# A change to a kernel

A Trainium2 kernel in raw Bass. Each change is traced through the code before it is run; then its result is given, and at the end why.

## The inputs

The reference program's inputs, by name, type and shape:

~~~text
x: float32 [64, 64, 256]
ctx_2048: float32 [64, 64, 256]
mask_BxS2_bk0: bool [64, 64]
L0_xattn_Wq: float32 [64, 64]
L0_xattn_bq: float32 [64]
L0_xattn_Wk: float32 [64, 64]
L0_xattn_bk: float32 [64]
L0_xattn_Wv: float32 [64, 64]
L0_xattn_bv: float32 [64]
L0_xattn_Wo: float32 [64, 64]
L0_xattn_bo: float32 [64]
L0_ffn_gate_w: float32 [1024, 256]
L0_ffn_gate_b: float32 [1024]
L0_ffn_val_w: float32 [1024, 256]
L0_ffn_val_b: float32 [1024]
L0_ffn_out_w: float32 [256, 1024]
L0_ffn_out_b: float32 [256]
L1_ffn_w_gate_up: float32 [2048, 256]
L1_ffn_w_proj: float32 [256, 1024]
~~~

## The kernel

This version passes the check below. Parts that the changes do not touch are left out, as marked.

~~~python
from contextlib import ExitStack
import numpy as np
import concourse.bass as bass
from concourse import mybir
F32 = mybir.dt.float32
F16 = mybir.dt.float16
BF16 = mybir.dt.bfloat16
U8 = mybir.dt.uint8
ALU = mybir.AluOpType
ACT = mybir.ActivationFunctionType
AX = mybir.AxisListType
NS, CH, T = 64, 64, 256
PAIRS = NS // 2
P = 2 * CH
HEADS, HC = 8, 8
NH = 2 * HEADS
NG = NH // 4
HID = 4 * T
NK = T // 128
MSCALE = 64.0
ROUND = 12582912.0
EPS_LN = 1e-5
EPS_RMS = float(np.finfo(np.float32).eps)
PARTS = {**{k: NH for k in ("S", "mx", "T", "E")}, "pv": NG,
         **{k: 2 for k in ("proj", "u", "Bg", "Bv", "gB", "vB", "tB", "uB", "hB", "Cg", "Cu", "th", "aC", "hC", "sq",
                           "hn", "hT", "hh", "hl", "Cd", "hr", "hq")}}
INNER = {"xnP": 1, "xnB": 1, "xnD": 1, "xnC": 1, "rsP": 1, "rsB": 1, "rsC": 1, "rsD": 1, "sxB": 1,
         "rot": 1, "sx": 1, "ms": 3, "rs": 1}
DEEP = 3
SET_POOL = 2 * DEEP + 8
ORDER = {
    "pe": """Bg0:-5 Bd:-6 proj1:1 T6:-2 T7:-2 S13:-1 Bg1:-5 pv0:-2 S14:-1 T8:-2 S15:-1 T9:-2 x3T:-7 y:-4 Bv1:-5 pv1:-2
           T10:-2 S0:0 S1:0 T11:-2 Cg0:-7 mxp:-1 Cg1:-7 T12:-2 S2:0 T13:-2 S3:0 Cu0:-7 Cu1:-7 pv2:-2 T14:-2 S4:0
           T15:-2 xcT:-6 v:1 S5:0 T0:-1 S6:0 sc:-6 pv3:-2 hT0:-7 hT1:-7 S7:0 T1:-1 T2:-1 S8:0 pT:-6 Cd0:-7 S9:0
           Cd1:-7 T3:-1 S10:0 ro:-6 proj0:2 T4:-1 S11:0 xqT:-4 hqT:-5 S12:0 T5:-1 Bv0:-4""",
    "dve": """mx11:-1 mvC:-7 mvP:2 rc:-3 vB0:-5 gB0:-5 x2:-6 mx12:-1 mx13:-1 bsD:-6 gB1:-5 mvD:-6 mx14:-1 mx15:-1 xl:-7
           x1:-4 vB1:-5 bsB:-4 mx0:0 mx1:0 hB0:-5 aC0:-7 mvB:-4 mx2:0 aC1:-7 hC0:-7 hC1:-7 mx3:0 hB1:-5 mx4:0 amH:-5
           msk:-6 mx5:0 wx:-6 sx:-5 mx6:0 amB:-4 hl0:-7 mx7:0 hl1:-7 rs:-6 mx8:0 sxB:-4 mx9:0 x4:-7 mx10:0 bsP:3
           x3:-6 r1:2 bsC:-6""",
    "act": """E4:-2 E5:-2 pc:1 E6:-2 E7:-2 tB0:-5 E8:-2 xh:-7 E9:-2 tB1:-5 E10:-2 E11:-2 th0:-7 mxc:-1 u0:-2 th1:-7
           E12:-2 E13:-2 sq0:-7 sq1:-7 E14:-2 xcTc:-6 E15:-2 E0:-1 hn0:-7 hn1:-7 u1:-2 hh0:-7 pD:-6 hh1:-7 hr0:-5
           hr1:-5 pTc:-6 E1:-1 hi:1 vst:1 xr:-4 E2:-1 xq:-4 E3:-1 xqTc:-4 hqTc:-5""",
    "pool": """rsC:-7 xnC:-7 om:-4 xb:-5 uB0:-5 r2:1 rsD:-6 xnD:-6 rsP:2 uB1:-5 xnP:2 rsB:-4 ms:-7 xnB:-4 rot:1 hq0:-5
           hq1:-5 lo:1""",
    "sp": """xP:3 st:-8 sg:-2 or:-3 cB:-5 kq:1 ov:-2 xA:-2 md:0 cP:3 d1:-2""",
}
BANKS = ("Bd pv0 Cu1 hT0 Cd0 xqT",
         "proj1 y Cg1 v hqT",
         "Bg0 Bg1 Bv1 mxp Cu0 xcT sc hT1 ro",
         "x3T Cg0 pv2 pT proj0 Bv0")
BANK = {name: bank for bank, names in enumerate(BANKS) for name in names.split()}
READER = {"proj0": "r1", "proj1": "pc", "v": "vst", "mxp": "mxc", "pv0": "u0", "pv2": "u1", "y": "x1", "xqT": "xqTc",
          "Bg0": "gB0", "Bg1": "gB1", "Bv0": "vB0", "Bv1": "vB1", "hqT": "hqTc", "Bd": "x2", "xcT": "xcTc", "sc": "msk",
          "pT": "pTc", "ro": "x3", "x3T": "xl", "Cg0": "aC0", "Cg1": "aC1", "Cu0": "hC0", "Cu1": "hC1", "hT0": "hl0",
          "hT1": "hl1", "Cd0": "x4"}
def parse(order):
    steps = []
    for word in order.split():
        name, shift = word.split(":")
        steps.append((name, kind_of(name), part_of(name), int(shift)))
    return steps
def kind_of(name):
    kind = name.rstrip("0123456789")
    return kind if kind in PARTS else name
def part_of(name):
    return int(name[len(kind_of(name)):] or 0)
STEPS = {engine: parse(order) for engine, order in ORDER.items()}
SHIFTS = {name: shift for steps in STEPS.values() for name, _, _, shift in steps}
FIRST, LAST = -max(SHIFTS.values()), PAIRS - 1 - min(SHIFTS.values())
def runs(it, shift):
    return not isinstance(it, int) or 0 <= it + shift < PAIRS
def turn_before(bank, it, name=None):
    turns = [n for n, _, _, _ in STEPS["pe"] if n in BANK and BANK[n] == bank]
    at = turns.index(name) if name else 0
    for back in range(1, 8 * len(turns)):
        before = turns[(at - back) % len(turns)]
        then = it - (back > at) * ((back - at - 1) // len(turns) + 1)
        if runs(then, SHIFTS[before]):
            reader = READER[before]
            return kind_of(reader), then + SHIFTS[before], part_of(reader)
    return None
def need(eng, sem, value):
    if isinstance(value, int) and value <= 0:
        return
    eng.wait_ge(sem, value)
START = -SHIFTS["bsP"]
LAYER0_AT, TURN_AT = START + 3, START + 3
def over_iterations(eng, body, prepare=None):
    for it in range(FIRST, LAST + 1):
        if prepare:
            prepare(it)
        body(it)
def build(nc, x, ctx, mask, w_small, biases, gate_wT, gate_b, val_wT, val_b, out_wT, out_b,
          gu_w, p_w, c_tab, c_row, out):
    with ExitStack() as stack:
        def sb(name, shape, dt=F32):
            return stack.enter_context(nc.sbuf_tensor(name, shape, dt))
        def sem(name):
            return stack.enter_context(nc.semaphore(name))
        psS = stack.enter_context(nc.psum_tensor("psS", [P, 2, 512], F32))
        psT = stack.enter_context(nc.psum_tensor("psT", [P, 2, 512], F32))
        psW = stack.enter_context(nc.psum_tensor("psW", [P, 4, 512], F32))
        tab = sb("tab", [P, 2 * T + P])
        cosT, sinT, ident = tab[:, 0:T], tab[:, T:2 * T], tab[:, 2 * T:2 * T + P]
        identb = sb("identb", [P, P], BF16)
        wsm = sb("wsm", [P, 6, P])
        wqk, wv, wo = wsm[:, 0:4, :], wsm[:, 4, :], wsm[:, 5, :]
# ... lines 108 to 122 left out
        WB = 2 * HID
# ... lines 124 to 127 left out
        gsc = sb("gsc", [P, WB // 64], BF16)
        xP, cP, xnP = sb("xP", [P, T]), sb("cP", [P, T]), sb("xnP", [P, T])
        stP, mvP, rsP = sb("stP", [P, 6]), sb("mvP", [P, 2]), sb("rsP", [P, 2])
        r1, r2, r3, rot = (sb(n, [P, 2, T]) for n in ("r1", "r2", "r3", "rot"))
        pc = sb("pc", [P, 2 * T])
        hl = sb("hl", [P, 4, T], F16)
        KQ = [sb(f"KQ{i}", [P, 2, NG, T], F16) for i in range(DEEP)]
        vst = [sb(f"vst{i}", [P, NK, NH, 32]) for i in range(DEEP)]
        mx = sb("mx", [P, 2, NK, NH])
        mxs = sb("mxs", [NH, T], F16)
# ... lines 138 to 142 left out
        rden_d = nc.dram_tensor("rden_d", (4, NG * T), F32, kind="Internal").ap()
        xA, x1 = sb("xA", [P, T]), sb("x1", [P, T])
        stB, mvB, rsB = sb("stB", [P, 6]), sb("mvB", [P, 2]), sb("rsB", [P, 2])
        xnB, xrB = sb("xnB", [P, T]), sb("xrB", [P, T])
        xqB, xqT = sb("xqB", [P, T], BF16), sb("xqT", [P, NK, P], BF16)
        sB = sb("sB", [P, 11])
        gB, vB, uB, hB = (sb(n, [P, HID]) for n in ("gB", "vB", "uB", "hB"))
        tB = stage[:, 2, HID:2 * HID]
        hrB = uB
        hqB, hqT = sb("hqB", [P, HID], BF16), sb("hqT", [P, 8, P], BF16)
        x1b, x2 = sb("x1b", [P, T]), sb("x2", [P, T])
        stD, mvD, rsD = sb("stD", [P, 6]), sb("mvD", [P, 2]), sb("rsD", [P, 2])
        xnD, cB = sb("xnD", [P, T]), sb("cB", [P, T])
        xcT = sb("xcT", [P, 4, P])
        mk8, wD = sb("mk8", [P, PAIRS, CH], U8), sb("wD", [P, CH])
        valid = sb("valid", [P, PAIRS])
# ... lines 159 to 172 left out
        S = {n: sem(n) for n in names + kinds + [f"{k}_inner" for k in INNER]}
        def after(eng, kind, pair, part=0):
            parts = PARTS.get(kind, 1)
            need(eng, S[kind], pair * parts + part + 1)
        def after_dma(eng, kind, pair, transfers=1):
            need(eng, S[kind], 16 * transfers * (pair + 1))
        def after_inner(eng, kind, pair, part, i):
            need(eng, S[f"{kind}_inner"], INNER[kind] * (pair * PARTS.get(kind, 1) + part) + i)
        def after_apart(sp, kind, pair):
            need(sp, S[kind], pair * PARTS.get(kind, 1) + PARTS.get(kind, 1))
        block = stack.enter_context(nc.Block())
# ... lines 184 to 187 left out
        def row(ap, width):
            return ap.rearrange("(o n) -> o n", o=1).broadcast_to([P, width])
        @block.sync
        def _(sp):
# ... lines 192 to 218 left out
            def body(it):
                for name, _, _, shift in STEPS["sp"]:
                    if not runs(it, shift):
                        continue
                    p = it + shift
                    if name == "xP":
                        after_apart(sp, "xnP", p - 1)
                        sp.dma_start(xP[:], x_p[p]).then_inc(S["xP"], 16)
                    elif name == "cP":
                        after_apart(sp, "v", p - 1)
                        after_apart(sp, "proj", p - 1)
                        sp.dma_start(cP[:], ctx_p[p]).then_inc(S["cP"], 16)
                    elif name == "kq":
                        after_apart(sp, "lo", p)
                        after_apart(sp, "T", p - DEEP)
                        for r, (k, q) in enumerate(((1, 2), (1, 3), (0, 2))):
                            for side, part in enumerate((k, q)):
                                sp.dma_start(KQ[p % DEEP][r::4, side, :, :], hl[:, part, :]).then_inc(S["kq"], 16)
                    elif name == "md":
                        after_apart(sp, "mxc", p)
                        sp.dma_start(KQ[p % DEEP][31::32, 1, :, :], mxs[:]).then_inc(S["md"], 16)
                    elif name == "ov":
                        after_apart(sp, "u", p)
                        after_apart(sp, "om", p - 1)
                        sp.dma_start(oV[:], uA[0::4, :, :]).then_inc(S["ov"], 16)
                    elif name == "sg":
                        after_apart(sp, "u", p)
                        after_apart(sp, "rc", p - 1)
                        sp.dma_start(den[:], uA[1::32, :, :]).then_inc(S["sg"], 16)
                    elif name == "d1":
                        after_apart(sp, "rc", p)
                        need(sp, S["or"], 64 * p)
                        sp.dma_start(rden_d.rearrange("j (b c) -> (j b) c", c=32), rden[:]).then_inc(S["d1"], 16)
                    elif name == "or":
                        need(sp, S["d1"], 16 * (p + 1))
                        after_apart(sp, "om", p - 1)
                        for j in range(4):
                            sp.dma_start(oR[32 * j:32 * j + 32, :],
                                         rden_d[j:j + 1, :].broadcast_to([HC, NG * T])).then_inc(S["or"], 16)
                    elif name == "xA":
                        after_apart(sp, "x1", p - 1)
                        sp.dma_start(xA[:], x_p[p]).then_inc(S["xA"], 16)
                    elif name == "cB":
                        after_apart(sp, "ro", p - 1)
                        sp.dma_start(cB[:], ctx_p[p]).then_inc(S["cB"], 16)
                    elif name == "st":
                        after_apart(sp, "x4", p)
                        sp.dma_start(out_p[p], x4[:, p % 2, :]).then_inc(S[("st_even", "st_odd")[p % 2]], 16)
            over_iterations(sp, body, prepare)
            sp.wait_ge(S["st_even"], 16 * PAIRS // 2)
            sp.wait_ge(S["st_odd"], 16 * PAIRS // 2)
        @block.tensor
        def _(pe):
            pe.wait_ge(S["c_in"], 16 * 2)
            pe.wait_ge(S["set_pool"], SET_POOL)
            pe.wait_ge(S["k_in"], 16 * DEEP)
            nc.tensor.matmul(psW[:, 0, 0:1], wo, bv_c, start=True, stop=True).then_inc(S["bv_ready"], 1)
            pe.wait_ge(S["set_dve"], 1)
            def bank_free(bank, it):
                before = turn_before(bank, it)
                if before is not None:
                    after(pe, *before)
            def prepare(it):
                if it == LAYER0_AT:
                    pe.wait_ge(S["ws_ready"], 3)
                    nc.tensor.matmul(psT[:, 1, 0:3], ones[:], wsum[:], start=True, stop=True)\
                        .then_inc(S["gam_ready"], 1)
                block = it - TURN_AT
                if 0 <= block < 3:
                    qw = wb[:, block, :].rearrange("p (r n) -> p r n", n=128)
                    pe.wait_ge(S["q_ready"], block + 1)
                    for half in range(2):
                        bank_free(half, it)
                        pe.wait_ge(S["qT_used"], 2 * block + half)
                        bank = psW[:, half, :].bitcast(BF16)
                        for j in range(8):
                            m = nc.tensor.transpose(bank[:, 128 * j:128 * j + 128], qw[:, 8 * half + j, :], identb[:])
                        m.then_inc(S["qT_ready"], 1)
                    pe.wait_ge(S["qT_used"], 2 * block + 2)
            def body(it):
                for name, kind, n, shift in STEPS["pe"]:
# ... lines 300 to 302 left out
                    g, r = n // 4, slice(32 * (n % 4), 32 * (n % 4) + 32)
                    if name in BANK:
                        bank = psW[:, BANK[name], :]
                        before = turn_before(BANK[name], it, name)
                        if before is not None:
                            after(pe, *before)
                    if kind == "S":
                        if n == 0:
                            after_dma(pe, "kq", p, 6)
                        after(pe, "mx", p, n - 2)
                        r = slice(32 * (n % 4), 32 * (n % 4) + 31)
                        for k in range(NK):
                            m = nc.tensor.matmul(psS[:, n % 2, T * k:T * k + T],
                                                 KQ[p % DEEP][r, 1, g, 128 * k:128 * k + 128],
                                                 KQ[p % DEEP][r, 0, g, :], start=True, stop=True)
                    elif kind == "T":
                        if n == 0:
                            after_dma(pe, "md", p)
                        if n == 1 and p == 0:
                            pe.wait_ge(S["gam_read"], 1)
                        after(pe, "E", p, n - 2)
                        for k in range(NK):
                            m = nc.tensor.matmul(psT[:, n % 2, T * k:T * k + T],
                                                 KQ[p % DEEP][r, 0, g, 128 * k:128 * k + 128],
                                                 KQ[p % DEEP][r, 1, g, :], start=True, stop=True)
                    elif kind == "mxp":
                        after(pe, "mx", p, NH - 1)
                        for k in range(NK):
                            m = nc.tensor.transpose(bank[0:NH, 128 * k:128 * k + 128], mx[:, p % 2, k, :], ident)
                    elif kind == "pv":
                        if n == 0:
                            after(pe, "vst", p)
                        after(pe, "E", p, 4 * n + 3)
                        bank = psW[:, BANK[f"pv{n // 2 * 2}"], T * (n % 2):T * (n % 2) + T]
                        for k in range(NK):
                            for j in range(4):
                                m = nc.tensor.matmul(bank[32 * j:32 * j + 32, :], vst[p % DEEP][:, k, 4 * n + j, :],
                                                     prob[:, (4 * n + j) % 8, k, :], start=(k == 0),
                                                     stop=(k == NK - 1), tile_position=(0, 32 * j))
                    elif kind == "y":
                        after(pe, "om", p)
                        m = nc.tensor.matmul(bank[:, 0:T], wo, oTA[:], start=True, stop=True)
                    elif kind == "proj":
                        if n == 0:
                            after(pe, "xnP", p)
                            after_dma(pe, "cP", p)
                        for f, j in enumerate((2 + n, n)):
                            m = nc.tensor.matmul(bank[:, T * f:T * f + T], wqk[:, j, :], (cP, xnP)[f][:],
                                                 start=True, stop=True)
                    elif kind == "v":
                        after_dma(pe, "cP", p)
                        for k in range(NK):
                            m = nc.tensor.matmul(bank[:, P * k:P * k + P], cP[:, 128 * k:128 * k + 128], wv,
                                                 start=True, stop=True)
                    elif kind == "xqT":
                        after(pe, "xq", p)
                        for k in range(NK):
                            m = nc.tensor.transpose(bank.bitcast(BF16)[:, 128 * k:128 * k + 128],
                                                    xqB[:, 128 * k:128 * k + 128], identb[:])
                    elif kind in ("Bg", "Bv"):
                        if n == 0:
                            after(pe, "xqTc", p)
                        if p == 0:
                            pe.wait_ge(S["w0_ready"], 3)
                        for k in range(NK):
                            m = nc.tensor.matmul(bank, xqT[:, k, :],
                                                 (gT if kind == "Bg" else vT)[:, k, 512 * n:512 * n + 512],
                                                 start=(k == 0), stop=(k == NK - 1))
                    elif kind == "hqT":
                        after(pe, "hq", p, 1)
                        for c in range(8):
                            m = nc.tensor.transpose(bank.bitcast(BF16)[:, 128 * c:128 * c + 128],
                                                    hqB[:, 128 * c:128 * c + 128], identb[:])
                    elif kind == "Bd":
                        after(pe, "hqTc", p)
                        for c in range(8):
                            m = nc.tensor.matmul(bank[:, 0:T], hqT[:, c, :], oT[:, c, :], start=(c == 0), stop=(c == 7))
                    elif kind == "xcT":
                        after(pe, "xnD", p)
                        after_dma(pe, "cB", p)
                        for c in range(2 * NK):
                            m = nc.tensor.transpose(bank[:, 128 * c:128 * c + 128],
                                                    (xnD, cB)[c // NK][:, 128 * (c % NK):128 * (c % NK) + 128], ident)
                    elif kind == "sc":
                        after(pe, "xcTc", p)
                        for k in range(NK):
                            m = nc.tensor.matmul(bank[:, 0:P], xcT[:, k, :], xcT[:, NK + k, :],
                                                 start=(k == 0), stop=(k == NK - 1))
                    elif kind == "pT":
                        after(pe, "pD", p)
                        m = nc.tensor.transpose(bank[:, 0:P], pD[:], ident)
                    elif kind == "ro":
                        after(pe, "pTc", p)
                        m = nc.tensor.matmul(bank[:, 0:T], pTD[:], cB[:], start=True, stop=True)
                    elif kind == "x3T":
                        after(pe, "xnC", p)
                        for k in range(NK):
                            m = nc.tensor.transpose(bank[:, 128 * k:128 * k + 128],
                                                    xnC[:, 128 * k:128 * k + 128], ident)
                    elif kind in ("Cg", "Cu"):
                        if n == 0:
                            after(pe, "xl", p)
                        w = guT[:, :, HID * (kind == "Cu") + 512 * n:HID * (kind == "Cu") + 512 * n + 512]
                        for k in range(NK):
                            for part in (xhT, xlT):
                                m = nc.tensor.matmul(bank, part[:, k, :], w[:, k, :], start=(k == 0 and part is xhT),
                                                     stop=(k == NK - 1 and part is xlT))
                    elif kind == "hT":
                        after(pe, "hn", p, n)
                        for c in range(4):
                            m = nc.tensor.transpose(bank[:, 128 * c:128 * c + 128], hnC[:, n, 128 * c:128 * c + 128],
                                                    ident)
                    elif kind == "Cd":
                        after(pe, "hl", p, n)
                        for c in range(4 * n, 4 * n + 4):
                            for part in (hhT, hlT):
                                m = nc.tensor.matmul(psW[:, BANK["Cd0"], 0:T], part[:, c, :], pT[:, c, :],
                                                     start=(c == 0 and part is hhT), stop=(c == 7 and part is hlT))
                    m.then_inc(S[kind], 1)
            over_iterations(pe, body, prepare)
        @block.scalar
        def _(act):
            act.wait_ge(S["c_in"], 16 * 2)
            def flat(t):
                return t.rearrange("p a b -> p (a b)")
            def prepare(it):
                if it == START:
                    act.wait_ge(S["w1_first"], 16)
                    nc.scalar.copy(wb[:, 0, :], stage[:, 3, :]).then_inc(S["w_cast"], 1)
                if it == START + 1:
                    act.wait_ge(S["w1_in"], 32)
                    for n in range(2):
                        nc.scalar.copy(wb[:, 1 + n, :], late[n]).then_inc(S["w_cast"], 1)
                if it == START + 2:
                    act.wait_ge(S["w0_in"], 48)
# ... lines 438 to 441 left out
                if 0 <= n < 3:
                    for half in range(2):
                        act.wait_ge(S["qT_ready"], 2 * n + half + 1)
                        bank = psW[:, half, :].bitcast(BF16)
                        if n < 2:
                            dst = guT[:, :, HID * n + 512 * half:HID * n + 512 * half + 512]\
                                .rearrange("p k (r q) -> p r k q", r=4)
                            src = bank.rearrange("p (r k q) -> p r k q", r=4, k=2)
                        else:
                            dst = pT[:, :, 128 * half:128 * half + 128]
                            src = bank.rearrange("p (k q) -> p k q", k=8)
                        nc.scalar.copy(dst, src).then_inc(S["qT_used"], 1)
            def body(it):
                for name, kind, n, shift in STEPS["act"]:
# ... lines 456 to 458 left out
                    if kind == "E":
# ... lines 460 to 462 left out
                        if n == 0 and p == 0:
                            act.wait_ge(S["w_cast"], 3)
                        m = nc.scalar.activation(flat(prob[:, n % 8, :, :]), psT[:, n % 2, :], ACT.Exp,
                                                 scale=float(HC) ** -0.5)
                    elif kind == "mxc":
                        after(act, "mxp", p)
                        after_dma(act, "md", p - 1)
                        m = nc.scalar.activation(mxs[:], psW[0:NH, BANK["mxp"], 0:T], ACT.Copy, scale=1.0 / MSCALE)
                    elif kind == "u":
                        after(act, "pv", p, 2 * n + 1)
                        after_dma(act, "ov", p - 1)
                        after_dma(act, "sg", p - 1)
                        m = nc.scalar.copy(flat(uA[:, 2 * n:2 * n + 2, :]), psW[:, BANK[f"pv{2 * n}"], :])
                    elif kind == "pc":
                        after(act, "proj", p, 1)
                        after(act, "r2", p - 1)
                        m = nc.scalar.copy(pc[:], psW[:, BANK["proj1"], :])
                    elif kind == "vst":
                        after(act, "v", p)
                        after(act, "pv", p - DEEP, NG - 1)
                        m = nc.scalar.copy(vst[p % DEEP][:, :, :, 0::4], psW[:, BANK["v"], 0:NK * P]
                                           .rearrange("p (c h d) -> p c h d", c=NK, d=HC))
                    elif kind == "hi":
                        after(act, "rot", p)
                        after_dma(act, "kq", p - 1, 6)
                        m = nc.scalar.copy(hl[:, 1:3, :], rot[:])
                    elif kind == "xr":
                        after(act, "sxB", p)
                        after(act, "xq", p - 1)
                        m = nc.scalar.activation(xrB[:], xnB[:], ACT.Copy, scale=sB[:, 3:4], bias=ROUND)
                    elif kind == "xq":
                        after(act, "xr", p)
                        after(act, "xqT", p - 1)
                        m = nc.scalar.activation(xqB[:], xrB[:], ACT.Copy, bias=-ROUND)
                    elif kind == "xqTc":
                        after(act, "xqT", p)
                        after(act, "Bg", p - 1, 1)
                        after(act, "Bv", p - 1, 1)
                        m = nc.scalar.copy(flat(xqT[:]), psW[:, BANK["xqT"], :].bitcast(BF16)[:, 0:T])
                    elif kind == "tB":
                        after(act, "gB", p, n)
                        after(act, "hB", p - 1, n)
                        m = nc.scalar.activation(tB[:, 512 * n:512 * n + 512], gB[:, 512 * n:512 * n + 512], ACT.Tanh,
                                                 scale=0.5)
                    elif kind == "hr":
                        after(act, "sx", p)
                        after(act, "hq", p - 1, n)
                        m = nc.scalar.activation(hrB[:, 512 * n:512 * n + 512], hB[:, 512 * n:512 * n + 512], ACT.Copy,
                                                 scale=sB[:, 6:7], bias=ROUND)
                    elif kind == "hqTc":
                        after(act, "hqT", p)
                        after(act, "Bd", p - 1)
                        m = nc.scalar.copy(flat(hqT[:]), psW[:, BANK["hqT"], :].bitcast(BF16))
                    elif kind == "xcTc":
                        after(act, "xcT", p)
                        after(act, "sc", p - 1)
                        m = nc.scalar.activation(flat(xcT[:]), psW[:, BANK["xcT"], :], ACT.Copy, scale=float(T) ** -0.25)
                    elif kind == "pD":
                        after(act, "wx", p)
                        after(act, "pT", p - 1)
                        after(act, "rs", p - 1)
                        for b in range(2):
                            h = slice(CH * b, CH * b + CH)
                            m = nc.scalar.activation(pD[h, h], wD[h, :], ACT.Exp, bias=sD[h, 1:2],
                                                     accum_out=sD[h, 2:3])
                    elif kind == "pTc":
                        after(act, "pT", p)
                        after(act, "ro", p - 1)
                        m = nc.scalar.copy(pTD[:], psW[:, BANK["pT"], 0:P])
                    elif kind == "xh":
                        after(act, "x3T", p)
                        after(act, "Cg", p - 1, 1)
                        after(act, "Cu", p - 1, 1)
                        m = nc.scalar.copy(flat(xhT[:]), psW[:, BANK["x3T"], 0:T])
                    elif kind == "th":
                        after(act, "Cg", p, n)
                        after(act, "aC", p - 1, n)
                        m = nc.scalar.activation(tC[:, n, :], psW[:, BANK[f"Cg{n}"], :], ACT.Tanh, scale=0.5)
                    elif kind == "sq":
                        after(act, "hC", p, n)
# ... lines 543 to 548 left out
                    elif kind == "hh":
                        after(act, "hT", p, n)
                        after(act, "Cd", p - 1, n)
                        m = nc.scalar.copy(flat(hhT[:, 4 * n:4 * n + 4, :]), psW[:, BANK[f"hT{n}"], :])
                    m.then_inc(S[kind], 1)
            over_iterations(act, body, prepare)
        @block.gpsimd
        def _(pool):
# ... lines 557 to 560 left out
            pool.wait_ge(S["tab_in"], 16)
            nc.gpsimd.tensor_copy(identb[:], ident).then_inc(S["set_pool"], 1)
            for i in range(DEEP):
                nc.gpsimd.memset(vst[i][:], 1.0).then_inc(S["set_pool"], 1)
            nc.gpsimd.memset(pD[:], 0.0).then_inc(S["set_pool"], 1)
            nc.gpsimd.memset(rnd[:], ROUND).then_inc(S["set_pool"], 1)
# ... lines 567 to 569 left out
            def body(it):
                for name, kind, n, shift in STEPS["pool"]:
# ... lines 572 to 574 left out
                    def inner(i, ins):
                        ins.then_inc(S[f"{kind}_inner"], 1)
                        after_inner(pool, kind, p, n, i)
# ... lines 578 to 581 left out
                        after(pool, ready, p)
                        inner(1, nc.gpsimd.tensor_tensor(rs[:, 0:1], mv[:, 1:2], eps[:, 0:1], ALU.add))
                        after(pool, last_use, p - 1)
                        m = nc.gpsimd.tensor_tensor(rs[:, 1:2], rs[:, 0:1], mhalf[:], ALU.pow)
                    elif kind in ("xnP", "xnB", "xnD", "xnC"):
                        dst, src, mv, rs, ready, last_use, part = {
                            "xnP": (xnP, xP, mvP, rsP, "rsP", "proj", 1), "xnB": (xnB, x1, mvB, rsB, "rsB", "xr", 0),
                            "xnD": (xnD, x2, mvD, rsD, "rsD", "xcT", 0),
                            "xnC": (xnC, x3, mvC, rsC, "rsC", "x3T", 0)}[kind]
                        centre = {"xnP": ceP, "xnB": ceB, "xnD": ceD, "xnC": ceC}[kind]
                        after(pool, ready, p)
                        inner(1, nc.gpsimd.tensor_tensor(centre[:], src[:], mv[:, 0:1].broadcast_to([P, T]),
                                                         ALU.subtract))
                        after(pool, last_use, p - 1, part)
                        m = nc.gpsimd.tensor_tensor(dst[:], centre[:], rs[:, 1:2].broadcast_to([P, T]), ALU.mult)
                    elif kind == "xb":
                        after(pool, "x1", p)
                        after(pool, "x2", p - 1)
                        m = nc.gpsimd.tensor_tensor(x1b[:], x1[:], ob_r[:], ALU.add)
                    elif kind == "r2":
                        after(pool, "pc", p)
                        after(pool, "rot", p - 1)
                        m = nc.gpsimd.tensor_tensor(r2[:], pc[:].rearrange("p (a t) -> p a t", a=2),
                                                    sinT.unsqueeze(1).broadcast_to([P, 2, T]), ALU.mult)
                    elif kind == "hq":
                        h = slice(512 * n, 512 * n + 512)
                        after(pool, "hr", p, n)
                        after(pool, "hqT", p - 1)
                        m = nc.gpsimd.tensor_tensor(hqB[:, h], hrB[:, h], rnd[:].broadcast_to([P, 512]), ALU.subtract)
                    elif kind == "rot":
                        after(pool, "r1", p)
                        after(pool, "r2", p)
                        inner(1, nc.gpsimd.tensor_tensor(r3[:], r1[:], r2[:], ALU.add))
                        after(pool, "hi", p - 1)
                        after(pool, "lo", p - 1)
                        m = nc.gpsimd.tensor_tensor(rot[:], r3[:], rope_b[:], ALU.add)
                    elif kind == "lo":
                        after(pool, "hi", p)
                        after_dma(pool, "kq", p - 1, 6)
                        m = nc.gpsimd.tensor_tensor(hl[:, 0::3, :], rot[:], hl[:, 1:3, :], ALU.subtract)
                    elif kind == "om":
                        after_dma(pool, "ov", p)
                        after_dma(pool, "or", p, 4)
                        after(pool, "y", p - 1)
                        m = nc.gpsimd.tensor_tensor(oTA[:], oV[:], oR[:], ALU.mult)
                    elif kind == "uB":
                        h = slice(512 * n, 512 * n + 512)
                        after(pool, "gB", p, n)
                        after(pool, "vB", p, n)
                        after(pool, "hq", p - 1, n)
                        m = nc.gpsimd.tensor_tensor(uB[:, h], gB[:, h], vB[:, h], ALU.mult)
                    elif kind == "ms":
                        after(pool, "sq", p, 1)
                        inner(1, nc.gpsimd.tensor_tensor(msC[:, 0:1], ssq[:, 0:1], ssq[:, 1:2], ALU.add))
                        inner(2, nc.gpsimd.tensor_tensor(msC[:, 1:2], msC[:, 0:1], eps[:, 2:3], ALU.mult))
# ... lines 637 to 642 left out
        def _(dve):
            steps = [0]
            def setup_step(ins):
                steps[0] += 1
                ins.then_inc(S["set_step"], 1)
                dve.wait_ge(S["set_step"], steps[0])
            dve.wait_ge(S["c_in"], 16 * 2)
            dve.wait_ge(S["tab_in"], 16)
            dve.wait_ge(S["bv_ready"], 1)
            nc.vector.tensor_tensor(bo_c[:], psW[:, 0, 0:1], small[:, 4:5], ALU.add).then_inc(S["set_dve"], 1)
            dve.wait_ge(S["set_dve"], 1)
            for i in range(2):
# ... lines 655 to 659 left out
            def grouped(t):
                return t.rearrange("p (g e) -> p g e", e=64)
            def each(t):
                return t[:].unsqueeze(2).broadcast_to([P, WB // 64, 64])
# ... lines 664 to 712 left out
            def body(it):
                for name, kind, n, shift in STEPS["dve"]:
# ... lines 715 to 717 left out
                    def inner(i, ins, wait=True):
                        ins.then_inc(S[f"{kind}_inner"], 1)
                        if wait:
                            after_inner(dve, kind, p, n, i)
# ... lines 722 to 728 left out
                    elif kind == "rc":
                        after_dma(dve, "sg", p)
                        need(dve, S["d1"], 16 * p)
                        m = nc.vector.reciprocal(rden[:], den[:])
                    elif kind == "x1":
                        after(dve, "y", p)
                        after_dma(dve, "xA", p)
                        after(dve, "xnB", p - 1)
                        after(dve, "xb", p - 1)
                        m = nc.vector.scalar_tensor_tensor(out=x1[:], in0=psW[:, BANK["y"], 0:T], scalar=bo_c[:, 0:1],
                                                           in1=xA[:], op0=ALU.add, op1=ALU.add)
                    elif kind in ("bsP", "bsB", "bsD", "bsC"):
                        src, st, ready = {"bsP": (xP, stP, "xP"), "bsB": (x1, stB, "x1"), "bsD": (x2, stD, "x2"),
                                          "bsC": (x3, stC, "x3")}[kind]
                        if kind == "bsP":
                            after_dma(dve, ready, p)
                        else:
                            after(dve, ready, p)
                        m = nc.vector.bn_stats(st[:], src[:])
                    elif kind in ("mvP", "mvB", "mvD", "mvC"):
                        st, mv, ready, last_use = {"mvP": (stP, mvP, "bsP", "xnP"), "mvB": (stB, mvB, "bsB", "xnB"),
                                                   "mvD": (stD, mvD, "bsD", "xnD"),
                                                   "mvC": (stC, mvC, "bsC", "xnC")}[kind]
                        after(dve, last_use, p - 1)
                        after(dve, ready, p)
                        m = nc.vector.bn_aggr(mv[:], st[:])
                    elif kind == "r1":
                        after(dve, "proj", p, 0)
                        after(dve, "rot", p - 1)
                        m = nc.vector.tensor_tensor(r1[:], psW[:, BANK["proj0"], :].rearrange("p (a t) -> p a t", a=2),
                                                    cosT.unsqueeze(1).broadcast_to([P, 2, T]), ALU.mult)
                    elif kind in ("amB", "amH"):
# ... lines 761 to 766 left out
                    elif kind == "sxB":
                        after(dve, "amB", p)
                        after(dve, "xr", p - 1)
                        inner(1, nc.vector.tensor_scalar(sB[:, 1:2], sB[:, 0:1], 1e-5, 1.0 / 127.0, ALU.max, ALU.mult))
                        nc.vector.tensor_tensor(sB[:, 8:10], gam_q[:, 0:2], sB[:, 1:2].broadcast_to([P, 2]), ALU.mult)
                        m = nc.vector.reciprocal(sB[:, 3:4], sB[:, 1:2])
                    elif kind in ("gB", "vB"):
                        h = slice(512 * n, 512 * n + 512)
                        dst, bias, of, sc, bank = {"gB": (gB, gb_r, "Bg", sB[:, 8:9], BANK[f"Bg{n}"]),
                                                   "vB": (vB, vb_r, "Bv", sB[:, 9:10], BANK[f"Bv{n}"])}[kind]
                        after(dve, of, p, n)
                        after(dve, "uB", p - 1, n)
                        if kind == "gB":
                            after(dve, "tB", p - 1, n)
                        if n == 0:
                            after(dve, "sxB", p)
                        m = nc.vector.scalar_tensor_tensor(out=dst[:, h], in0=psW[:, bank, :], scalar=sc,
                                                           in1=bias[:, h], op0=ALU.mult, op1=ALU.add)
                    elif kind == "hB":
# ... lines 786 to 791 left out
                    elif kind == "sx":
# ... lines 793 to 796 left out
                        m = nc.vector.reciprocal(sB[:, 6:7], sB[:, 5:6])
                    elif kind == "x2":
                        after(dve, "Bd", p)
                        after(dve, "sx", p)
                        after(dve, "xb", p)
                        after(dve, "x3", p - 1)
                        after(dve, "xnD", p - 1)
                        m = nc.vector.scalar_tensor_tensor(out=x2[:], in0=psW[:, BANK["Bd"], 0:T], scalar=sB[:, 10:11],
                                                           in1=x1b[:], op0=ALU.mult, op1=ALU.add)
                    elif kind == "msk":
# ... lines 807 to 823 left out
                        m = nc.vector.scalar_tensor_tensor(out=x3[:], in0=psW[:, BANK["ro"], 0:T], scalar=sD[:, 4:5],
                                                           in1=x2[:], op0=ALU.mult, op1=ALU.add)
# ... lines 826 to 859 left out
SPREAD = np.arange(P).reshape(NG, 4, HC).transpose(1, 2, 0).reshape(P)
def tables():
    c = SPREAD % HC
    half = HC // 2
    inv_freq = (np.float32(1.0) / np.float32(10000.0) ** (np.arange(0, HC, 2, dtype=np.float32) / np.float32(HC)))
    pos = np.arange(T, dtype=np.float32)[None, :] * inv_freq.astype(np.float32)[c % half][:, None]
    sign = np.where(c < half, -1.0, 1.0).astype(np.float32)[:, None]
    tab = np.concatenate([np.cos(pos), np.sin(pos) * sign, np.eye(P, dtype=np.float32)], axis=1)
    return np.ascontiguousarray(tab.astype(np.float32)), np.full((4, NG * T), -MSCALE, np.float16)
def twice(w):
    both = np.zeros((P, P), np.float32)
    both[:CH, :CH] = both[CH:, CH:] = w
    return both
def kernel(x, ctx_2048, mask_BxS2_bk0, L0_xattn_Wq, L0_xattn_bq, L0_xattn_Wk, L0_xattn_bk, L0_xattn_Wv, L0_xattn_bv,
# ... lines 874 to 882 left out
    arrays = {
# ... lines 884 to 886 left out
        "biases": np.stack([np.tile(b, 2)[SPREAD] for b in (bk, bk[turned], bq, bq[turned])]
                           + [np.tile(np.asarray(L0_xattn_bo), 2), np.tile(np.asarray(L0_xattn_bv), 2)[SPREAD]], axis=1),
# ... lines 889 to 895 left out
    for name, a in arrays.items():
        a = np.ascontiguousarray(a)
        sent[f"in_{name}"] = a
        args.append(nc.dram_tensor(f"in_{name}", a.shape, mybir.dt.from_np(a.dtype), kind="ExternalInput").ap())
    out = nc.dram_tensor("out", (NS, CH, T), F32, kind="ExternalOutput").ap()
# ... lines 901 to 903 left out
~~~

## The check

Each version is built for the chip and then run in the instruction-level simulator with its race detector on. The run must end, and the outputs must be finite and agree with the reference within bounds. A version can fail by a data race, a semaphore race, a deadlock, NaN or inf, wrong values, a read of memory that it has not written, or a refusal by the build. The simulator fills memory that was never written with NaN and refuses most reads of bytes that still belong to an earlier tile.

## Change 1, to the kernel above

~~~diff
--- before.py
+++ after.py
@@ -32,25 +32,25 @@
     "pe": """Bg0:-5 Bd:-6 proj1:1 T6:-2 T7:-2 S13:-1 Bg1:-5 pv0:-2 S14:-1 T8:-2 S15:-1 T9:-2 x3T:-7 y:-4 Bv1:-5 pv1:-2
            T10:-2 S0:0 S1:0 T11:-2 Cg0:-7 mxp:-1 Cg1:-7 T12:-2 S2:0 T13:-2 S3:0 Cu0:-7 Cu1:-7 pv2:-2 T14:-2 S4:0
            T15:-2 xcT:-6 v:1 S5:0 T0:-1 S6:0 sc:-6 pv3:-2 hT0:-7 hT1:-7 S7:0 T1:-1 T2:-1 S8:0 pT:-6 Cd0:-7 S9:0
-           Cd1:-7 T3:-1 S10:0 ro:-6 proj0:2 T4:-1 S11:0 xqT:-4 hqT:-5 S12:0 T5:-1 Bv0:-4""",
+           Cd1:-7 T3:-1 S10:0 ro:-6 proj0:2 T4:-1 S11:0 xqT:-4 S12:0 T5:-1 Bv0:-4""",
     "dve": """mx11:-1 mvC:-7 mvP:2 rc:-3 vB0:-5 gB0:-5 x2:-6 mx12:-1 mx13:-1 bsD:-6 gB1:-5 mvD:-6 mx14:-1 mx15:-1 xl:-7
            x1:-4 vB1:-5 bsB:-4 mx0:0 mx1:0 hB0:-5 aC0:-7 mvB:-4 mx2:0 aC1:-7 hC0:-7 hC1:-7 mx3:0 hB1:-5 mx4:0 amH:-5
            msk:-6 mx5:0 wx:-6 sx:-5 mx6:0 amB:-4 hl0:-7 mx7:0 hl1:-7 rs:-6 mx8:0 sxB:-4 mx9:0 x4:-7 mx10:0 bsP:3
            x3:-6 r1:2 bsC:-6""",
     "act": """E4:-2 E5:-2 pc:1 E6:-2 E7:-2 tB0:-5 E8:-2 xh:-7 E9:-2 tB1:-5 E10:-2 E11:-2 th0:-7 mxc:-1 u0:-2 th1:-7
            E12:-2 E13:-2 sq0:-7 sq1:-7 E14:-2 xcTc:-6 E15:-2 E0:-1 hn0:-7 hn1:-7 u1:-2 hh0:-7 pD:-6 hh1:-7 hr0:-5
-           hr1:-5 pTc:-6 E1:-1 hi:1 vst:1 xr:-4 E2:-1 xq:-4 E3:-1 xqTc:-4 hqTc:-5""",
+           hr1:-5 pTc:-6 E1:-1 hi:1 vst:1 xr:-4 E2:-1 xq:-4 E3:-1 xqTc:-4""",
     "pool": """rsC:-7 xnC:-7 om:-4 xb:-5 uB0:-5 r2:1 rsD:-6 xnD:-6 rsP:2 uB1:-5 xnP:2 rsB:-4 ms:-7 xnB:-4 rot:1 hq0:-5
            hq1:-5 lo:1""",
-    "sp": """xP:3 st:-8 sg:-2 or:-3 cB:-5 kq:1 ov:-2 xA:-2 md:0 cP:3 d1:-2""",
+    "sp": """xP:3 st:-8 sg:-2 or:-3 cB:-5 kq:1 ov:-2 xA:-2 ht:-5 md:0 cP:3 d1:-2""",
 }
 BANKS = ("Bd pv0 Cu1 hT0 Cd0 xqT",
-         "proj1 y Cg1 v hqT",
+         "proj1 y Cg1 v",
          "Bg0 Bg1 Bv1 mxp Cu0 xcT sc hT1 ro",
          "x3T Cg0 pv2 pT proj0 Bv0")
 BANK = {name: bank for bank, names in enumerate(BANKS) for name in names.split()}
 READER = {"proj0": "r1", "proj1": "pc", "v": "vst", "mxp": "mxc", "pv0": "u0", "pv2": "u1", "y": "x1", "xqT": "xqTc",
-          "Bg0": "gB0", "Bg1": "gB1", "Bv0": "vB0", "Bv1": "vB1", "hqT": "hqTc", "Bd": "x2", "xcT": "xcTc", "sc": "msk",
+          "Bg0": "gB0", "Bg1": "gB1", "Bv0": "vB0", "Bv1": "vB1", "Bd": "x2", "xcT": "xcTc", "sc": "msk",
           "pT": "pTc", "ro": "x3", "x3T": "xl", "Cg0": "aC0", "Cg1": "aC1", "Cu0": "hC0", "Cu1": "hC1", "hT0": "hl0",
           "hT1": "hl1", "Cd0": "x4"}
 def parse(order):
@@ -255,6 +255,11 @@
                         for j in range(4):
                             sp.dma_start(oR[32 * j:32 * j + 32, :],
                                          rden_d[j:j + 1, :].broadcast_to([HC, NG * T])).then_inc(S["or"], 16)
+                    elif name == "ht":
+                        after_apart(sp, "hq", p)
+                        after_apart(sp, "Bd", p - 1)
+                        for c in range(8):
+                            sp.dma_start_transpose(out=hqT[:, c, :], in_=hqB[:, 128 * c:128 * c + 128]).then_inc(S["ht"], 16)
                     elif name == "xA":
                         after_apart(sp, "x1", p - 1)
                         sp.dma_start(xA[:], x_p[p]).then_inc(S["xA"], 16)
@@ -368,13 +373,8 @@
                             m = nc.tensor.matmul(bank, xqT[:, k, :],
                                                  (gT if kind == "Bg" else vT)[:, k, 512 * n:512 * n + 512],
                                                  start=(k == 0), stop=(k == NK - 1))
-                    elif kind == "hqT":
-                        after(pe, "hq", p, 1)
-                        for c in range(8):
-                            m = nc.tensor.transpose(bank.bitcast(BF16)[:, 128 * c:128 * c + 128],
-                                                    hqB[:, 128 * c:128 * c + 128], identb[:])
                     elif kind == "Bd":
-                        after(pe, "hqTc", p)
+                        after_dma(pe, "ht", p, 8)
                         for c in range(8):
                             m = nc.tensor.matmul(bank[:, 0:T], hqT[:, c, :], oT[:, c, :], start=(c == 0), stop=(c == 7))
                     elif kind == "xcT":
@@ -509,10 +509,6 @@
                         after(act, "hq", p - 1, n)
                         m = nc.scalar.activation(hrB[:, 512 * n:512 * n + 512], hB[:, 512 * n:512 * n + 512], ACT.Copy,
                                                  scale=sB[:, 6:7], bias=ROUND)
-                    elif kind == "hqTc":
-                        after(act, "hqT", p)
-                        after(act, "Bd", p - 1)
-                        m = nc.scalar.copy(flat(hqT[:]), psW[:, BANK["hqT"], :].bitcast(BF16))
                     elif kind == "xcTc":
                         after(act, "xcT", p)
                         after(act, "sc", p - 1)
@@ -606,7 +602,7 @@
                     elif kind == "hq":
                         h = slice(512 * n, 512 * n + 512)
                         after(pool, "hr", p, n)
-                        after(pool, "hqT", p - 1)
+                        after_dma(pool, "ht", p - 1, 8)
                         m = nc.gpsimd.tensor_tensor(hqB[:, h], hrB[:, h], rnd[:].broadcast_to([P, 512]), ALU.subtract)
                     elif kind == "rot":
                         after(pool, "r1", p)
~~~

### Trace

1. The hunks in order.
   - ORDER "pe" loses `hqT:-5`.
   - ORDER "act" loses `hqTc:-5`.
   - ORDER "sp" gains `ht:-5` between `xA:-2` and `md:0`.
   - BANKS row 1 loses `hqT`, and READER loses its pair.
   - SP body gains eight `dma_start_transpose` from hqB to hqT, each adding 16 to S["ht"].
   - PE loses the hqT block (bank 1, identb), and `Bd` now waits on S["ht"].
   - ACT loses the hqTc copy, which waited on hqT and on Bd of p - 1.
   - Pool `hq` waits on S["ht"] in place of S["hqT"].

2. Bank 1. The PE order now gives the turns proj1, y, Cg1, v. `turn_before` for proj1 at iteration `it` steps back to v of the previous iteration, whose reader is vst. Before the change the preceding turn was hqT with reader hqTc. For y it returns proj1 with reader pc, for Cg1 it returns y with reader x1, and for v it returns Cg1 with reader aC1. Each use of the bank still follows the reader of the use before it, and hqT no longer writes there. `bank_free(1, it)` in PE `prepare` takes the first turn, proj1, and so the same v/vst. The bank bookkeeping holds.

3. Operands. hqB is `[P, HID]` BF16 with HID = 1024, and hqT is `[P, 8, P]` BF16. Each transfer reads hqB[:, 128c : 128c+128] and writes hqT[:, c, :], both 128 × 128. The Trainium skill asks of a DMA transpose an issuing queue of SP or ACT, a 2-byte dtype, an SBUF destination, partitions a multiple of 16 and 32-byte alignment. Slices start 256 bytes apart within their tensors, so only the unseen base addresses bear on alignment. The layout matches the old one: hqT[:, c, :] is chunk c transposed, as the eight PE transposes and the copy made it. No other transposing DMA is printed, and all eight are on SP, a single stream.

4. Name of the semaphore. S is built from `names + kinds + [...]`, and lines 159 to 172, partly left out, define `names` and `kinds`. Whether "ht" lands there cannot be read. `kind_of("ht")` gives "ht", distinct from "hT" in PARTS, so `PARTS.get` yields 1 part. If `kinds` comes from STEPS the key exists, but that is not printed.

5. Counts on S["ht"]. Eight transfers at 16 make 128 per pair. `after_dma(pe, "ht", p, 8)` needs 128·(p+1): 128 for pair 0, 2176 for pair 16, 4096 for pair 31. Could transfers of pair p+1 help meet the wait of pair p? The SP step for p+1 first waits `after_apart(sp, "Bd", p)`, and Bd of p itself needed the full 128·(p+1). Two pairs are therefore never in flight together, and the wait is met only by a whole set.

6. Memory order. hqB is written by hq on Pool, and `after_apart(sp, "hq", p)` needs 2·p + 2, both halves. The next hq overwrites hqB after 128·p from ht, so those reads are complete. hqT is overwritten after Bd of p - 1, its only printed reader. The waits carried by the deleted blocks are all replaced.

7. Place of `ht` in the SP queue. Does anything ahead of it in the same SP iteration depend on it? SP executes its waits in program order. At SP iteration j the steps are xP, st, sg, or, cB, kq, ov, xA, then ht of pair j - 5. kq waits for lo of pair j + 1, run by Pool at its iteration j after hq0 and hq1 of pair j - 5, so hq is no obstacle on that side. xA of pair j - 2 waits `after_apart(sp, "x1", p - 1)`, that is x1 of pair j - 3.

8. Where x1 of pair j - 3 runs. `x1:-4` puts it at DVE iteration j + 1. That DVE list reads `... vB0:-5 gB0:-5 x2:-6 mx12:-1 ... xl:-7 x1:-4 ...`, so x2 of pair j + 1 - 6 = j - 5 is ahead of it. x2 begins with `after(dve, "Bd", p)`. `Bd:-6` runs pair j - 5 at PE iteration j + 1, and now begins with `after_dma(pe, "ht", p, 8)` for pair j - 5. That pair's transfers are the ht step of SP iteration j, behind xA.

9. Small numbers, early trips. FIRST = -3. At SP iteration 2, xA is pair 0 and waits x1 ≥ 0, which `need` skips. At iteration 3 it is pair 1 and waits x1 ≥ 1, produced at DVE iteration 4, where x2 is pair -2 and does not run. At iteration 4 it is pair 2 and waits x1 ≥ 2, produced at DVE iteration 5, where x2 is pair -1 and does not run. ht at iterations 3 and 4 is pairs -2 and -1, skipped. No cycle so far.

10. The first trip with ht. At SP iteration 5, xA is pair 3 and waits S["x1"] ≥ 3. x1 pairs 0, 1 and 2 run at DVE iterations 4, 5 and 6, so the third increment needs DVE iteration 6. There x2 is pair 0, `runs(6, -6)` is true, and it waits S["Bd"] ≥ 1. Bd of pair 0 is at PE iteration 6 and waits S["ht"] ≥ 128. SP has issued no ht transfer: its first, pair 0, is the next step after the blocked xA. S["ht"] stays at 0.

11. Is there another supplier that breaks the ring? S["ht"] is incremented only in the new SP step, S["Bd"] only by the Bd matmul, and S["x1"] only by the DVE x1 step. The printed engine bodies walk STEPS in order, with no skipping beyond `runs`. In the earlier code Bd waited on hqTc, fed by PE and ACT, so SP was absent from this ring; the new dependency puts SP in it. The ring is xA (SP 5) → x1 pair 2 (DVE 6) → behind x2 pair 0 (DVE 6) → Bd pair 0 (PE 6) → ht pair 0 (SP 5) → behind xA. It does not depend on timing.

12. Other places around the new step. `ov`, ahead of xA at SP 5, waits u of pair 3 and om of pair 2. om is at Pool 6, ahead of Pool's hq for pair 1; even if hq there later blocks on ht of pair 0, om itself comes first. md and d1, behind ht, wait on work of iteration 6, and are now unreachable too. The last trips are never run.

13. Weighing. The transfers look legal, the counts are whole, and the reuse waits cover hqB and hqT. The unknowns are the unseen `names`/`kinds` lines and the builder's own checks on the transpose call, either of which would be met earlier as a refusal. The wait ring of step 11 is certain on every schedule once the kernel runs, before pair 0 leaves the second stage. The forecast is a run that stops with SP at xA of pair 3, DVE at x2 of pair 0 and PE at Bd of pair 0.

Verdict before the run: it deadlocks (chance of passing: 4 in 100).

### Result

The version deadlocked.

~~~text
DeadlockException: Deadlock detected!
simulate(): machine quiescent with 41 timeline(s) still parked — deadlock:
  core 0 I-10164: parked on SemWait { wait: SyncWait { sync_type: semaphore, id: 139, ant_name: Some("proj"), wait_mode: sem_ge_imm, wait_value: Some(16), wait_reg: None }, receive_overhead_ns: 4 }
  core 0 I-13819: parked on SemWait { wait: SyncWait { sync_type: semaphore, id: 147, ant_name: Some("x2"), wait_mode: sem_ge_imm, wait_value: Some(1), wait_reg: None }, receive_overhead_ns: 35 }
  core 0 I-16697: parked on SemWait { wait: SyncWait { sync_type: semaphore, id: 123, ant_name: Some("Bd"), wait_mode: sem_ge_imm, wait_value: Some(1), wait_reg: None }, receive_overhead_ns: 11 }
  core 0 I-228: parked on SemWait { wait: SyncWait { sync_type: semaphore, id: 151, ant_name: Some("x1"), wait_mode: sem_ge_imm, wait_value: Some(3), wait_reg: None }, receive_overhead_ns: 0 }
  core 0 I-2405: parked on SemWait { wait: SyncWait { sync_type: semaphore, id: 214, ant_name: Some("ht"), wait_mode: sem_ge_imm, wait_value: Some(128), wait_reg: None }, receive_overhead_ns: 29 }
[cut]
~~~

## Trying a fix

Steps 8 to 11 found this ring. The message parks on x1 ≥ 3 (SP's xA, pair 3), Bd ≥ 1 (DVE's x2, pair 0) and ht ≥ 128 (PE's Bd, pair 0). A repair must issue ht ahead of xA; after kq, its hq wait is already met.

~~~diff
--- before.py
+++ after.py
@@ -43,5 +43,5 @@
     "pool": """rsC:-7 xnC:-7 om:-4 xb:-5 uB0:-5 r2:1 rsD:-6 xnD:-6 rsP:2 uB1:-5 xnP:2 rsB:-4 ms:-7 xnB:-4 rot:1 hq0:-5
            hq1:-5 lo:1""",
-    "sp": """xP:3 st:-8 sg:-2 or:-3 cB:-5 kq:1 ov:-2 xA:-2 ht:-5 md:0 cP:3 d1:-2""",
+    "sp": """xP:3 st:-8 sg:-2 or:-3 cB:-5 kq:1 ht:-5 ov:-2 xA:-2 md:0 cP:3 d1:-2""",
 }
 BANKS = ("Bd pv0 Cu1 hT0 Cd0 xqT",
~~~

At SP iteration j, ht needs hq of pair j - 5 from Pool iteration j and Bd of pair j - 6 from PE iteration j. The printed waits of the steps ahead of it also reach no further than iteration j, so the ring opens. The transposes then execute for the first time, and could expose a layout, race or count fault up to 4096. Left-out waits are a smaller risk. Chance of passing: 85 in 100.

The patched version passed the check.

The run confirms that the new place of `ht` opens the ring; the patched version was not run on a chip. The patch cures the fault and keeps all eight transposes. `ov` and `xA` now stand behind the waits of `ht`. Between `ov` and `xA` would also break the printed ring. "A repair must issue ht ahead of xA" is too strict: the ring needs both steps in SP's list, so issuing the transposes from ACT's queue, at a place whose own earlier waits have been followed, could open it too (not run). "its hq wait is already met" is false for pairs 26 to 31, where `kq` no longer runs; `ht` then waits itself.

## Why change 1 failed

The rule is in the code: each engine runs its STEPS in order, waits included, so a step needed by work that an earlier wait of the same list awaits can never be issued. Before the change the transposes and their copy stood in the PE and ACT lists, where the waiting `xA` of pair 3 held up neither for pair 0. A chip would hang too (not run): the Trainium skill, in its page on debugging hangs, names unsatisfiable semaphore waits as a cause of kernel hangs.

The trace in hindsight. Steps 8 and 10 decided it, and they hold. Steps 3 and 4 rested on what is not printed: the base addresses, and whether `kinds` holds "ht". The first result settles the second: the message prints a semaphore named "ht". The pass of the patched version settles, for the build and the simulator only, that the transposes are accepted and that the counts and reuse waits of steps 5 and 6 hold. The trace named no second fault, and the run showed none.

To carry over. When work moves from one engine's ordered list to a queue that also serves other stages, follow each wait ahead of the new step, through the in-order lists of the other engines, to see whether any of them needs that step first.
